# Transformer block: rotary cross-attention, causal self-attention, routed expert feed-forward

A Trainium2 kernel in raw Bass, and a series of changes to it. Each change is traced through the code, then its result is given.

The kernel normalises 512 query rows, projects and rotates them, then streams 16 chunks of 512 keys, writing split keys to `kscr`, values to `vscr` and per-chunk score maxima to `mpart`. A second loop of 64 key blocks reloads `kp` and `vt` through three slots each, exponentiates scores and accumulates the output in PSUM; causal self-attention and a loop over 36 experts follow. The projection, router and expert products are done as three float32r matmuls on high and low parts, mostly built by `split`. Each engine counts its signalled instructions on one semaphore, each `Lane` counts 16 per DMA, and explicit `wait` calls on recorded marks order readers and writers. `barrier()` waits for every engine and lane before a group of buffers is released.

## The inputs

The reference program's inputs, by name, type and shape:

~~~text
x: float32 [1, 512, 512]
ctx_1024: float32 [1, 8192, 512]
itok_BxS_0_4095: int32 [1, 512]
itok_BxS2_1_4095: int32 [1, 8192]
L0_xattn_W_q: float32 [512, 512]
L0_xattn_b_q: float32 [512]
L0_xattn_W_kv: float32 [512, 1024]
L0_xattn_b_kv: float32 [1024]
L0_xattn_W_o: float32 [512, 512]
L0_xattn_b_o: float32 [512]
L0_attn_w_qkv: float32 [512, 1536]
L0_attn_w_o: float32 [512, 512]
L0_attn_log_scale: float32 [16]
L0_ffn_router_w: float32 [32, 512]
L0_ffn_router_bias: float32 [32]
L0_ffn_gate_w: float32 [32, 128, 512]
L0_ffn_up_w: float32 [32, 128, 512]
L0_ffn_down_w: float32 [32, 512, 128]
L0_ffn_sgate_w: float32 [512, 512]
L0_ffn_sup_w: float32 [512, 512]
L0_ffn_sdown_w: float32 [512, 512]
~~~

## The kernel

This version passes the check below.

~~~python
import math
from contextlib import ExitStack
import concourse.bass as bass
from concourse import mybir
F32 = mybir.dt.float32
F32R = mybir.dt.float32r
I32 = mybir.dt.int32
ALU = mybir.AluOpType
ACT = mybir.ActivationFunctionType
AX = mybir.AxisListType.X
T = 512
D = 512
NKEY = 8192
NCH = 16
NE = 36
SCALE = 1.0 / math.sqrt(32.0)
EPS = 1e-5
MAGIC = 12582912.0
INV2PI = 0.15915494309189535
P2A = 6.28125
P2B = 0.0019350051879882812
P2C = 3.019915981956753e-07
HALF_PI = 1.5707963267948966
NEG = -1.0e30
class Engine:
    def __init__(self, e, sem):
        self.e, self.sem, self.n, self.seen = e, sem, 0, {}
    def wait(self, *marks):
        for m in marks:
            if m is None:
                continue
            if isinstance(m, list):
                self.wait(*m)
                continue
            sem, value = m
            if self.seen.get(id(sem), 0) < value:
                self.e.wait_ge(sem, value)
                self.seen[id(sem)] = value
    def sig(self, ins):
        self.n += 1
        ins.then_inc(self.sem, 1)
        return (self.sem, self.n)
    def last(self):
        return (self.sem, self.n) if self.n else None
class Lane:
    def __init__(self, sem):
        self.sem, self.n = sem, 0
    def dma(self, q, out, in_):
        out, in_ = (a.bitcast(F32) if a.dtype == F32R else a for a in (out, in_))
        q.e.dma_start(out, in_).then_inc(self.sem, 16)
        self.n += 16
        return (self.sem, self.n)
def build(nc, A, out):
    top = ExitStack()
    with top:
        def sem(name):
            return top.enter_context(nc.semaphore(name))
        PE = Engine(nc.tensor, sem("pe_done"))
        DV = Engine(nc.vector, sem("dve_done"))
        AC = Engine(nc.scalar, sem("act_done"))
        PL = Engine(nc.gpsimd, sem("pool_done"))
        SP = Engine(nc.sync, sem("sp_done"))
        lanes = []
        def lane(name):
            lanes.append(Lane(sem(name)))
            return lanes[-1]
        def stack():
            st = ExitStack()
            def sb(name, shape, dt=F32):
                return st.enter_context(nc.sbuf_tensor(name, shape, dt))
            return st, sb
        def barrier():
            marks = [x.last() for x in (PE, DV, AC, PL)] + [(l.sem, l.n) for l in lanes if l.n]
            for x in (PE, DV, AC, PL, SP):
                x.wait(marks)
        def split(src, hi, lo, ready, free=None, lo_engine=None):
            AC.wait(ready, free)
            m = AC.sig(nc.scalar.copy(hi, src))
            x = lo_engine or DV
            x.wait(ready, free, m)
            return x.sig(x.e.tensor_tensor(lo, src, hi.bitcast(F32), ALU.subtract))
        def mm3(o, lh, ll, rh, rl, nk, first=True, last=True, between=None):
            for k in range(nk):
                nc.tensor.matmul(o, lh(k), rh(k), start=first and k == 0, stop=False)
                nc.tensor.matmul(o, lh(k), rl(k), start=False, stop=False)
                ins = nc.tensor.matmul(o, ll(k), rh(k), start=False, stop=last and k == nk - 1)
                if between and k < nk - 1:
                    between()
            return ins
        kscr = nc.dram_tensor("kscr", (4, NCH, 2, 128, 512), F32, kind="Internal").ap()
        vscr = nc.dram_tensor("vscr", (NCH, 128, 4, 512), F32, kind="Internal").ap()
        cscr = nc.dram_tensor("cscr", (8, 2, 2, 16, 2, 512), F32, kind="Internal").ap()
        wscr = nc.dram_tensor("wscr", (NE, 512), F32, kind="Internal").ap()
        PS = top.enter_context(nc.psum_tensor("PS", [128, 8, 512], F32))
        base, sbp = stack()
        ident = sbp("ident", [128, 128])
        cst = sbp("cst", [128, 48])
        ones = sbp("ones", [128, 32])
        X = sbp("X", [128, 4, 512])
        st6 = sbp("st6", [128, 4, 6])
        mv = sbp("mv", [128, 4, 2])
        rstd = sbp("rstd", [128, 4])
        epst = sbp("epst", [128, 1])
        l_c = lane("l_const")
        l_a = lane("l_a")
        l_b = lane("l_b")
        l_w = lane("l_w")
        t_const = l_c.dma(SP, ident[:, :], A["c_ident"])
        t_const = l_c.dma(SP, cst[:, :], A["cst"])
        t_x = l_a.dma(SP, X[:, :, :], A["x"].rearrange("o (t p) d -> p (o t) d", p=128))
        t_ones = DV.sig(nc.vector.memset(ones[:, :], 1.0))
        t_eps = DV.sig(nc.vector.memset(epst[:, :], EPS))
        def layernorm_T(src, xn, hT, lT, ready, free=None):
            DV.wait(ready)
            for t in range(4):
                m = DV.sig(nc.vector.bn_stats(st6[:, t, :], src[:, t, :]))
            DV.wait(m)
            for t in range(4):
                m = DV.sig(nc.vector.bn_aggr(mv[:, t, :], st6[:, t, :]))
            AC.wait(m, t_eps)
            m = AC.sig(nc.scalar.activation(rstd[:, :], mv[:, :, 1], ACT.Sqrt, bias=epst[:, 0:1]))
            DV.wait(m)
            m = DV.sig(nc.vector.reciprocal(rstd[:, :], rstd[:, :]))
            DV.wait(m, free)
            norm = []
            for t in range(4):
                norm.append(DV.sig(nc.vector.tensor_scalar(xn[:, t, :], src[:, t, :], mv[:, t, 0:1], rstd[:, t:t + 1],
                                                           ALU.subtract, ALU.mult)))
            return transpose_split(lambda t, c: xn[:, t, c * 128:(c + 1) * 128], hT, lT, norm, free)
        def transpose_split(blk, hT, lT, ready, free=None):
            PE.wait(ready, t_const, free)
            tr = []
            for c in range(4):
                for t in range(4):
                    ins = nc.tensor.transpose(PS[:, c, t * 128:(t + 1) * 128], blk(t, c), ident[:, :])
                tr.append(PE.sig(ins))
            done = []
            for c in range(4):
                done.append(split(PS[:, c, :], hT[:, c, :], lT[:, c, :], tr[c], free))
            return done
        cross, sbc = stack()
        qh = sbc("qh", [128, 4, 512], F32R)
        ql = sbc("ql", [128, 4, 512], F32R)
        mpart = sbc("mpart", [128, 16, 4, NCH])
        s1, sb1 = stack()
        Wh = sb1("Wh", [128, 4, 1024], F32R)
        Wl = sb1("Wl", [128, 4, 1024], F32R)
        Qbd = sb1("Qbd", [128, 16, 512], F32R)
        t_qbd0 = PL.sig(nc.gpsimd.memset(Qbd[:, :, :].bitcast(F32), 0.0))
        p0, sb0 = stack()
        wq = sb0("wq", [128, 4, 512])
        wqh = sb0("wqh", [128, 4, 512], F32R)
        wql = sb0("wql", [128, 4, 512], F32R)
        wkv = sb0("wkv", [128, 4, 1024])
        posi = sb0("posi", [128, 1536], I32)
        ang = sb0("ang", [128, 1536])
        nn = sb0("nn", [128, 1536])
        red = sb0("red", [128, 1536])
        cs3 = sb0("cs3", [128, 3, 1536])
        xn = sb0("xn", [128, 4, 512])
        xh = sb0("xh", [128, 4, 512], F32R)
        xl = sb0("xl", [128, 4, 512], F32R)
        t_wq = l_w.dma(SP, wq[:, :, :], A["wq"].rearrange("(k p) n -> p k n", p=128))
        tp = None
        for b in range(8):
            tp = l_b.dma(AC, posi[16 * b:16 * b + 16, 0:1024],
                         A["pos_k"][0:1, b * 1024:(b + 1) * 1024].to_broadcast([16, 1024]))
        tp = l_b.dma(AC, posi[:, 1024:1536], A["pos_q"].to_broadcast([128, 512]))
        t_wq = l_w.dma(SP, wkv[:, :, :], A["wkv"].rearrange("(k p) n -> p k n", p=128))
        def sincos(a, n_, r, cosv, sinv, ready):
            done = []
            for shift, dst in ((0.0, sinv), (0.25, cosv)):
                DV.wait(ready, done)
                m = DV.sig(nc.vector.tensor_scalar(n_, a, INV2PI, shift, ALU.mult, ALU.add))
                DV.wait(m)
                m = DV.sig(nc.vector.tensor_scalar(n_, n_, MAGIC, MAGIC, ALU.add, ALU.subtract))
                DV.wait(m)
                m = DV.sig(nc.vector.scalar_tensor_tensor(r, n_, -P2A, a, ALU.mult, ALU.add))
                for part in (P2B, P2C):
                    DV.wait(m)
                    m = DV.sig(nc.vector.scalar_tensor_tensor(r, n_, -part, r, ALU.mult, ALU.add))
                if shift:
                    DV.wait(m)
                    m = DV.sig(nc.vector.tensor_scalar(r, r, HALF_PI, None, ALU.add))
                DV.wait(m)
                m = DV.sig(nc.vector.tensor_scalar(r, r, 3.1415925, -3.1415925, ALU.min, ALU.max))
                AC.wait(m)
                done.append(AC.sig(nc.scalar.activation(dst, r, ACT.Sin)))
            return done
        t_q = layernorm_T(X, xn, xh, xl, t_x)
        DV.wait(tp, t_const)
        m = DV.sig(nc.vector.tensor_copy(ang[:, :], posi[:, :]))
        DV.wait(m)
        m = DV.sig(nc.vector.tensor_scalar(ang[:, :], ang[:, :], cst[:, 0:1], None, ALU.mult))
        t_cs = sincos(ang[:, :], nn[:, :], red[:, :], cs3[:, 0, :], cs3[:, 1, :], m)
        DV.wait(t_cs)
        t_neg = DV.sig(nc.vector.tensor_scalar(cs3[:, 2, 0:1024], cs3[:, 1, 0:1024], -1.0, None, ALU.mult))
        t_sgn = DV.sig(nc.vector.tensor_scalar(cs3[:, 2, 1024:1536], cs3[:, 1, 1024:1536], cst[:, 1:2], None, ALU.mult))
        SP.wait(t_cs, t_neg)
        for s in range(2):
            for hf in range(2):
                for t, src in ((0, 0), (1, 2 - s)):
                    t_cscr = l_c.dma(SP, cscr[:, hf, s, :, t, :], cs3[:, src, hf * 512:(hf + 1) * 512])
        t_wqs = split(wq[:, :, :], wqh[:, :, :], wql[:, :, :], t_wq)
        t_wkv = split(wkv[:, :, :], Wh[:, :, :], Wl[:, :, :], t_wq)
        PE.wait(t_q, t_wqs)
        ev = []
        for g in range(4):
            ins = mm3(PS[:, 4 + g, :], lambda k: wqh[:, k, g * 128:(g + 1) * 128], lambda k: wql[:, k, g * 128:(g + 1) * 128],
                      lambda k: xh[:, k, :], lambda k: xl[:, k, :], 4)
            m = PE.sig(ins)
            AC.wait(m)
            if g == 0:
                AC.wait(t_wqs)
            ev.append(AC.sig(nc.scalar.activation(wq[:, g, :], PS[:, 4 + g, :], ACT.Identity, bias=cst[:, 8 + g:9 + g])))
        def swap(q, ln, dst, src):
            for hd in range(4):
                ln.dma(q, dst[32 * hd:32 * hd + 16, :, :], src[32 * hd + 16:32 * hd + 32, :, :])
                m_ = ln.dma(q, dst[32 * hd + 16:32 * hd + 32, :, :], src[32 * hd:32 * hd + 16, :, :])
            return m_
        SP.wait(ev, t_q)
        t_sw = swap(SP, l_b, xn, wq)
        cosq, sinq = cs3[:, 0, 1024:1536], cs3[:, 2, 1024:1536]
        DV.wait(ev, t_cs, t_sgn, t_sw)
        for g in range(4):
            a = DV.sig(nc.vector.tensor_tensor(wq[:, g, :], wq[:, g, :], cosq, ALU.mult))
            b = DV.sig(nc.vector.tensor_tensor(xn[:, g, :], xn[:, g, :], sinq, ALU.mult))
            DV.wait(a, b)
            m = DV.sig(nc.vector.tensor_tensor(wq[:, g, :], wq[:, g, :], xn[:, g, :], ALU.add))
        t_qs = split(wq[:, :, :], qh[:, :, :], ql[:, :, :], m)
        DV.wait(t_qs, t_qbd0)
        for hd in range(4):
            r = slice(32 * hd, 32 * hd + 32)
            t_qbd = DV.sig(nc.vector.tensor_copy(Qbd[r, hd::4, :], qh[r, :, :].bitcast(F32)))
        barrier()
        p0.close()
        s1b, sbx = stack()
        y = [sbx(f"y{i}", [128, 4, 512]) for i in range(1)]
        yh = [sbx(f"yh{i}", [128, 4, 512], F32R) for i in range(2)]
        yl = [sbx(f"yl{i}", [128, 4, 512], F32R) for i in range(2)]
        kr = sbx("kr", [128, 4, 512])
        ks = sbx("ks", [128, 4, 512])
        kh = [sbx(f"kh{i}", [128, 4, 512], F32R) for i in range(2)]
        kl = sbx("kl", [128, 4, 512], F32R)
        vo = [sbx(f"vo{i}", [128, 4, 512]) for i in range(1)]
        cs = [sbx(f"cs{i}", [128, 2, 512]) for i in range(2)]
        l_y = lane("l_y")
        l_cs = [lane(f"l_cs{i}") for i in range(2)]
        l_sw = lane("l_sw")
        l_ko = lane("l_ko")
        l_vo = lane("l_vo")
        yin, yhm, ylm, csm = {}, {}, {}, {}
        k_use, kh_out, kl_out, v_out, rope_done, khm = {}, {}, {}, {}, {}, {}
        maxfree = [None] * 3
        pairs = [0]
        bank = [0, [None, None]]
        def load_y(c):
            if c >= NCH:
                return
            SP.wait(yhm.get(c - 1), ylm.get(c - 1), rope_done.get(c - 2))
            yin[c] = l_y.dma(SP, y[0][:, :, :], A["y"][c].rearrange("p (k n) -> p k n", k=4))
            csm[c] = l_cs[c % 2].dma(SP, cs[c % 2][:, :, :],
                              cscr[c // 2, c % 2].rearrange("s f t n -> (s f) (t n)").rearrange("(r p) m -> r p m", r=1)
                              .to_broadcast([4, 32, 1024]))
        def split_y(c):
            if c >= NCH:
                return
            AC.wait(yin[c], k_use.get(c - 2))
            yhm[c] = AC.sig(nc.scalar.copy(yh[c % 2][:, :, :], y[0][:, :, :]))
            PL.wait(yin[c], k_use.get(c - 2), yhm[c])
            ylm[c] = PL.sig(nc.gpsimd.tensor_tensor(yl[c % 2][:, :, :], y[0][:, :, :], yh[c % 2][:, :, :].bitcast(F32),
                                                    ALU.subtract))
        def max_pair(c, i):
            h, qp = i // 2, i % 2
            g = h // 4
            b = pairs[0] % 3
            pairs[0] += 1
            PE.wait(khm[c], maxfree[b])
            for t in range(2):
                qt = 2 * qp + t
                ins = nc.tensor.matmul(PS[:, 2 * b + t, :], Qbd[:, h, qt * 128:(qt + 1) * 128], kh[c % 2][:, g, :],
                                       start=True, stop=True)
            m = PE.sig(ins)
            DV.wait(m)
            maxfree[b] = DV.sig(nc.vector.tensor_reduce(mpart[:, h, 2 * qp:2 * qp + 2, c], PS[:, 2 * b:2 * b + 2, :],
                                                        AX, ALU.max))
            return m
        max_last = {}
        load_y(0)
        split_y(0)
        load_y(1)
        for c in range(NCH + 1):
            todo = [(c - 1, i) for i in range(32)] if c >= 1 else []
            kev = []
            if c < NCH:
                split_y(c + 1)
                for u in range(8):
                    b = bank[0] % 2
                    bank[0] += 1
                    PE.wait(yhm[c], ylm[c], bank[1][b])
                    H, L = yh[c % 2], yl[c % 2]
                    def between():
                        if todo:
                            max_last[c - 1] = max_pair(*todo.pop(0))
                    if u < 4:
                        ins = mm3(PS[:, 6 + b, :], lambda k: Wh[:, k, u * 128:(u + 1) * 128],
                                  lambda k: Wl[:, k, u * 128:(u + 1) * 128], lambda k: H[:, k, :], lambda k: L[:, k, :], 4,
                                  between=between)
                    else:
                        j = u - 4
                        ins = mm3(PS[:, 6 + b, :], lambda k: H[:, k, j * 128:(j + 1) * 128],
                                  lambda k: L[:, k, j * 128:(j + 1) * 128], lambda k: Wh[:, k, 512:1024],
                                  lambda k: Wl[:, k, 512:1024], 4, between=between)
                    m = PE.sig(ins)
                    k_use[c] = m
                    AC.wait(m)
                    if u < 4:
                        AC.wait(rope_done.get(c - 1))
                        m = AC.sig(nc.scalar.activation(kr[:, u, :], PS[:, 6 + b, :], ACT.Identity,
                                                        bias=cst[:, 12 + u:13 + u]))
                        kev.append(m)
                    else:
                        AC.wait(v_out.get(c - 1))
                        m = AC.sig(nc.scalar.copy(vo[0][:, u - 4, :], PS[:, 6 + b, :]))
                        vlast = m
                    bank[1][b] = m
                    if u == 3:
                        SP.wait(kev)
                        t_sw = swap(SP, l_sw, ks, kr)
                        PL.wait(kev, csm[c])
                        cosb = cs[c % 2][:, 0, :]
                        sinb = cs[c % 2][:, 1, :]
                        PL.wait(t_sw)
                        for g in range(4):
                            a = PL.sig(nc.gpsimd.tensor_tensor(kr[:, g, :], kr[:, g, :], cosb, ALU.mult))
                            b_ = PL.sig(nc.gpsimd.tensor_tensor(ks[:, g, :], ks[:, g, :], sinb, ALU.mult))
                        PL.wait(a, b_)
                        t_rope = PL.sig(nc.gpsimd.tensor_tensor(kr[:, :, :], kr[:, :, :], ks[:, :, :], ALU.add))
                    between()
                SP.wait(vlast)
                v_out[c] = l_vo.dma(SP, vscr[c], vo[0][:, :, :])
                AC.wait(t_rope, max_last.get(c - 2), kh_out.get(c - 2))
                khm[c] = AC.sig(nc.scalar.copy(kh[c % 2][:, :, :], kr[:, :, :]))
                PL.wait(khm[c], kl_out.get(c - 1))
                rope_done[c] = PL.sig(nc.gpsimd.tensor_tensor(kl[:, :, :], kr[:, :, :], kh[c % 2][:, :, :].bitcast(F32),
                                                              ALU.subtract))
                load_y(c + 2)
                SP.wait(khm[c])
                kh_out[c] = l_ko.dma(SP, kscr[:, c, 0].rearrange("g p n -> p g n"), kh[c % 2][:, :, :])
                SP.wait(rope_done[c])
                kl_out[c] = l_ko.dma(SP, kscr[:, c, 1].rearrange("g p n -> p g n"), kl[:, :, :])
                kh_out[c] = kl_out[c]
            else:
                for x in todo:
                    max_pair(*x)
        barrier()
        s1b.close()
        s1.close()
        s2, sb2 = stack()
        OTh = sbc("OTh", [128, 4, 512], F32R)
        OTl = sbc("OTl", [128, 4, 512], F32R)
        Qs = sb2("Qs", [128, 16, 512], F32R)
        nm = sb2("nm", [128, 16, 4])
        nmT = sb2("nmT", [16, 512], F32R)
        kp = [sb2(f"kp{i}", [128, 4, 512], F32R) for i in range(3)]
        vt = [sb2(f"vt{i}", [128, 4, 128]) for i in range(3)]
        P = [sb2(f"P{i}", [128, 4, 512]) for i in range(4)]
        acc = [sb2(f"acc{i}", [128, 4, 512]) for i in range(2)]
        rec = sb2("rec", [128, 512])
        on = sb2("on", [128, 512])
        l_q = lane("l_q")
        l_k = [lane(f"l_k{i}") for i in range(3)]
        l_v = [lane(f"l_v{i}") for i in range(3)]
        def stack_rows(q, ln, dst, parts):
            for i, src in enumerate(parts):
                for hd in range(4):
                    m_ = ln.dma(q, dst[32 * i:32 * i + 32, hd::4, :], src[32 * hd:32 * hd + 32, :, :])
            return m_
        t_qst = stack_rows(SP, l_q, Qs, (qh, ql, qh))
        m = DV.sig(nc.vector.tensor_reduce(nm[:, :, :], mpart[:, :, :, :], AX, ALU.max, negate=True))
        PE.wait(m)
        for qt in range(4):
            ins = nc.tensor.transpose(PS[0:16, 0, qt * 128:(qt + 1) * 128], nm[:, :, qt], ident[:, :])
        m = PE.sig(ins)
        AC.wait(m)
        t_nmT = AC.sig(nc.scalar.copy(nmT[:, :], PS[0:16, 0, :]))
        SP.wait(t_nmT)
        t_qst = l_q.dma(SP, Qs[96:97, :, :], nmT[:, :])
        for i in range(3):
            t_k1 = PL.sig(nc.gpsimd.memset(kp[i][96:97, :, :].bitcast(F32), 1.0))
        NB = 4 * NCH
        kin, vin, qk_use, pv_use = {}, {}, {}, {}
        def load_k(n):
            if n >= NB:
                return
            g, c = n // NCH, n % NCH
            i = n % 3
            SP.wait(pv_use.get(n - 3), qk_use.get(n - 3))
            for r, hl in ((0, 0), (1, 0), (2, 1)):
                kin[n] = l_k[i].dma(SP, kp[i][32 * r:32 * r + 32, :, :], kscr[g, c, hl].rearrange("(h d) n -> d h n", h=4))
            vin[n] = l_v[i].dma(SP, vt[i][:, :, :], vscr[c][:, :, g * 128:(g + 1) * 128])
        for n in range(2):
            load_k(n)
        spfree = [t_nmT, None, None]
        npair = 0
        Pfree = {}
        expm = {}
        accm = {}
        O, DEN = PS[:, 6, :], PS[:, 7, :]
        ofree = None
        LAG = 2
        total = NB * 4
        PE.wait(t_qst, t_k1, t_ones)
        accw = [None, None]
        def on_pe(kt):
            return kt % 8 == 7
        for s in range(total + LAG):
            if s < total:
                n, j = s // 4, s % 4
                g, kt = s // 64, s % 64
                if j == 2:
                    load_k(n + 2)
                PE.wait(kin[n])
                for pr in range(2):
                    b = npair % 3
                    npair += 1
                    PE.wait(spfree[b])
                    for i in range(2):
                        hd = 2 * pr + i
                        ins = nc.tensor.matmul(PS[:, 2 * b + i, :], kp[n % 3][0:97, hd, j * 128:(j + 1) * 128],
                                               Qs[0:97, 4 * g + hd, :], start=True, stop=True)
                    m = PE.sig(ins)
                    if j == 3:
                        qk_use[n] = m
                    AC.wait(m, Pfree.get(s - 4), accm.get(s - 4))
                    expm[s, pr] = spfree[b] = AC.sig(nc.scalar.activation(
                        P[s % 4][:, 2 * pr:2 * pr + 2, :], PS[:, 2 * b:2 * b + 2, :], ACT.Exp, scale=SCALE))
                if not on_pe(kt):
                    a = acc[g % 2]
                    DV.wait(expm[s, 0], expm[s, 1])
                    if kt == 0:
                        DV.wait(accw[g % 2])
                        accm[s] = DV.sig(nc.vector.tensor_copy(a[:, :, :], P[s % 4][:, :, :]))
                    else:
                        DV.wait(DV.last())
                        accm[s] = DV.sig(nc.vector.tensor_tensor(a[:, :, :], a[:, :, :], P[s % 4][:, :, :], ALU.add))
                    acclast = accm[s]
            if s >= LAG:
                z = s - LAG
                n, j = z // 4, z % 4
                g, kt = z // 64, z % 64
                PE.wait(vin[n], expm[z, 0], expm[z, 1])
                if kt == 0:
                    PE.wait(ofree)
                for hd in range(4):
                    ins = nc.tensor.matmul(PS[32 * hd:32 * hd + 32, 6, :], vt[n % 3][:, j, 32 * hd:32 * hd + 32],
                                           P[z % 4][:, hd, :], start=kt == 0, stop=kt == 63)
                if on_pe(kt):
                    for hd in range(4):
                        ins = nc.tensor.matmul(PS[32 * hd:32 * hd + 32, 7, :], ones[:, :], P[z % 4][:, hd, :],
                                               start=kt == 7, stop=False)
                Pfree[z] = pv_use[n] = PE.sig(ins)
                if kt == 63:
                    PE.wait(accm[64 * g + 62])
                    for hd in range(4):
                        ins = nc.tensor.matmul(PS[32 * hd:32 * hd + 32, 7, :], ones[:, :], acc[g % 2][:, hd, :],
                                               start=False, stop=True)
                    accw[g % 2] = m = PE.sig(ins)
                    DV.wait(m)
                    m = DV.sig(nc.vector.reciprocal(rec[:, :], DEN))
                    DV.wait(m)
                    ofree = m = DV.sig(nc.vector.tensor_tensor(on[:, :], O, rec[:, :], ALU.mult))
                    DV.wait(m)
                    m = DV.sig(nc.vector.tensor_scalar(on[:, :], on[:, :], cst[:, 16 + g:17 + g], None, ALU.add))
                    DV.wait(m)
                    m = DV.sig(nc.vector.tensor_copy(OTh[:, g, :], on[:, :]))
                    DV.wait(m)
                    t_ot = DV.sig(nc.vector.tensor_tensor(OTl[:, g, :], on[:, :], OTh[:, g, :].bitcast(F32), ALU.subtract))
        barrier()
        s2.close()
        p3, sb3 = stack()
        def project(wname, OH, OL, extra, tagn):
            st, sbq = stack()
            w = sbq(f"w{tagn}", [128, 4, 512])
            wh = sbq(f"wh{tagn}", [128, 4, 512], F32R)
            wl = sbq(f"wl{tagn}", [128, 4, 512], F32R)
            t = l_w.dma(SP, w[:, :, :], A[wname].rearrange("(k p) n -> p k n", p=128))
            tb = None
            if extra is not None:
                bo = sbq(f"bo{tagn}", [128, 512])
                tb = l_c.dma(SP, bo[:, :], A[extra].to_broadcast([128, 512]))
            PE.wait(split(w[:, :, :], wh[:, :, :], wl[:, :, :], t))
            for qt in range(4):
                ins = mm3(PS[:, qt, :], lambda k: OH[:, k, qt * 128:(qt + 1) * 128], lambda k: OL[:, k, qt * 128:(qt + 1) * 128],
                          lambda k: wh[:, k, :], lambda k: wl[:, k, :], 4)
                m_ = PE.sig(ins)
                DV.wait(m_)
                m_ = DV.sig(nc.vector.tensor_tensor(X[:, qt, :], X[:, qt, :], PS[:, qt, :], ALU.add))
                if extra is not None:
                    DV.wait(m_, tb)
                    m_ = DV.sig(nc.vector.tensor_tensor(X[:, qt, :], X[:, qt, :], bo[:, :], ALU.add))
            return st, m_
        st, t_x = project("wo_x", OTh, OTl, "b_o", "x")
        barrier()
        st.close()
        cross.close()
        sa, sbs = stack()
        cs2 = sbs("cs2", [128, 2, 4, 512])
        sx, sby = stack()
        ang2 = sby("ang2", [128, 4, 512])
        n2 = sby("n2", [128, 4, 512])
        r2 = sby("r2", [128, 4, 512])
        ex = sby("ex", [128, 4])
        m = AC.sig(nc.scalar.activation(ex[:, :], cst[:, 4:8], ACT.Exp))
        t_i = l_a.dma(SP, n2[:, 0, :], A["c_pos"].to_broadcast([128, 512]))
        DV.wait(t_i)
        a = DV.sig(nc.vector.tensor_scalar(r2[:, 0, :], n2[:, 0, :], cst[:, 2:3], None, ALU.mult))
        DV.wait(a, m)
        for g in range(4):
            m = DV.sig(nc.vector.tensor_scalar(ang2[:, g, :], r2[:, 0, :], ex[:, g:g + 1], None, ALU.mult))
        t2 = sincos(ang2[:, :, :], n2[:, :, :], r2[:, :, :], cs2[:, 0, :, :], cs2[:, 1, :, :], m)
        DV.wait(t2)
        t_cs2 = DV.sig(nc.vector.tensor_scalar(cs2[:, 1, :, :], cs2[:, 1, :, :], cst[:, 1:2], None, ALU.mult))
        barrier()
        sx.close()
        sy, sbz = stack()
        QK = [sbz(f"QK{i}", [128, 16, 512], F32R) for i in range(2)]
        V2 = sbz("V2", [128, 4, 512])
        mask = sbz("mask", [128, 128])
        sz, sbw = stack()
        xn2 = sbw("xn2", [128, 4, 512])
        xh2 = sbw("xh2", [128, 4, 512], F32R)
        xl2 = sbw("xl2", [128, 4, 512], F32R)
        w3 = sbw("w3", [128, 4, 512])
        w3h = sbw("w3h", [128, 4, 512], F32R)
        w3l = sbw("w3l", [128, 4, 512], F32R)
        qk = sbw("qk", [128, 4, 512])
        qkh = sbw("qkh", [128, 4, 512], F32R)
        qkl = sbw("qkl", [128, 4, 512], F32R)
        t_mask = l_c.dma(SP, mask[:, :], A["c_mask"])
        t_xT = layernorm_T(X, xn2, xh2, xl2, t_x)
        use = None
        qks = None
        for part in range(3):
            SP.wait(use)
            t = l_w.dma(SP, w3[:, :, :], A["w_qkv"].rearrange("(k p) n -> p k n", p=128)[:, :, part * 512:(part + 1) * 512])
            t = split(w3[:, :, :], w3h[:, :, :], w3l[:, :, :], t, use)
            PE.wait(t, t_xT)
            evs = []
            for u in range(4):
                PE.wait(use)
                o = PS[:, 4 + u, :]
                if part < 2:
                    ins = mm3(o, lambda k: w3h[:, k, u * 128:(u + 1) * 128], lambda k: w3l[:, k, u * 128:(u + 1) * 128],
                              lambda k: xh2[:, k, :], lambda k: xl2[:, k, :], 4)
                else:
                    ins = mm3(o, lambda k: xh2[:, k, u * 128:(u + 1) * 128], lambda k: xl2[:, k, u * 128:(u + 1) * 128],
                              lambda k: w3h[:, k, :], lambda k: w3l[:, k, :], 4)
                m = PE.sig(ins)
                AC.wait(m, qks)
                evs.append(AC.sig(nc.scalar.copy((qk if part < 2 else V2)[:, u, :], o)))
            use = [m] + evs
            if part < 2:
                SP.wait(evs, qks)
                t = swap(SP, l_b, xn2, qk)
                DV.wait(t, evs, t_cs2)
                a = DV.sig(nc.vector.tensor_tensor(qk[:, :, :], qk[:, :, :], cs2[:, 0, :, :], ALU.mult))
                b = DV.sig(nc.vector.tensor_tensor(xn2[:, :, :], xn2[:, :, :], cs2[:, 1, :, :], ALU.mult))
                DV.wait(a, b)
                m = DV.sig(nc.vector.tensor_tensor(qk[:, :, :], qk[:, :, :], xn2[:, :, :], ALU.add))
                m = split(qk[:, :, :], qkh[:, :, :], qkl[:, :, :], m, qks)
                SP.wait(m)
                t_st = stack_rows(SP, l_q, QK[part], (qkh, qkl, qkh) if part == 0 else (qkh, qkh, qkl))
                qks = [m, t_st]
        barrier()
        sz.close()
        s4, sb4 = stack()
        Pm = [sb4(f"Pm{i}", [128, 512]) for i in range(3)]
        PT = [sb4(f"PT{i}", [128, 4, 128]) for i in range(3)]
        mx = sb4("mx", [128, 64])
        nb = sb4("nb", [128, 64])
        sm = sb4("sm", [128, 4, 16])
        ri = sb4("ri", [128, 4, 16])
        at = sb4("at", [128, 4, 512])
        units = [(qt, h) for qt in range(4) for h in range(16)]
        mk = {}
        t_at = []
        for s in range(len(units) + 2):
            if s < len(units):
                qt, h = units[s]
                w = 128 * (qt + 1)
                S_ = PS[:, s % 3, 0:w]
                PE.wait(mk.get(("e", s - 3)))
                m = PE.sig(nc.tensor.matmul(S_, QK[0][0:96, h, qt * 128:(qt + 1) * 128], QK[1][0:96, h, 0:w],
                                            start=True, stop=True))
                DV.wait(m, t_mask)
                dg = PS[:, s % 3, w - 128:w]
                m = DV.sig(nc.vector.tensor_tensor(dg, dg, mask[:, :], ALU.add))
                DV.wait(m)
                m = DV.sig(nc.vector.tensor_reduce(mx[:, s:s + 1], S_, AX, ALU.max))
                DV.wait(m)
                m = DV.sig(nc.vector.tensor_scalar(nb[:, s:s + 1], mx[:, s:s + 1], -SCALE, None, ALU.mult))
                AC.wait(m, mk.get(("t", s - 3)))
                mk["e", s] = AC.sig(nc.scalar.activation(Pm[s % 3][:, 0:w], S_, ACT.Exp, bias=nb[:, s:s + 1], scale=SCALE,
                                                         accum_out=sm[:, qt, h:h + 1]))
            if 1 <= s < len(units) + 1:
                z = s - 1
                qt, h = units[z]
                PE.wait(mk["e", z], mk.get(("c", z - 3)))
                for j in range(qt + 1):
                    ins = nc.tensor.transpose(PS[:, 3 + z % 3, j * 128:(j + 1) * 128], Pm[z % 3][:, j * 128:(j + 1) * 128],
                                              ident[:, :])
                mk["t", z] = PE.sig(ins)
                x, cp = (AC, nc.scalar.copy) if z % 2 else (DV, nc.vector.tensor_copy)
                x.wait(mk["t", z], mk.get(("v", z - 3)))
                mk["c", z] = x.sig(cp(PT[z % 3][:, 0:qt + 1, :],
                                      PS[:, 3 + z % 3, 0:128 * (qt + 1)].rearrange("p (j n) -> p j n", n=128)))
            if s >= 2:
                z = s - 2
                qt, h = units[z]
                o = PS[:, 6 + qt % 2, h * 32:(h + 1) * 32]
                PE.wait(mk["c", z])
                if h == 0 and qt >= 2:
                    PE.wait(t_at[qt - 2])
                for j in range(qt + 1):
                    ins = nc.tensor.matmul(o, PT[z % 3][:, j, :], V2[:, j, h * 32:(h + 1) * 32], start=j == 0, stop=j == qt)
                mk["v", z] = m = PE.sig(ins)
                if h == 15:
                    DV.wait(m, mk["e", z])
                    m = DV.sig(nc.vector.reciprocal(ri[:, qt, :], sm[:, qt, :]))
                    DV.wait(m)
                    t_at.append(DV.sig(nc.vector.tensor_tensor(
                        at[:, qt, :].rearrange("p (h d) -> p h d", d=32),
                        PS[:, 6 + qt % 2, :].rearrange("p (h d) -> p h d", d=32),
                        ri[:, qt, :].rearrange("p (h o) -> p h o", o=1).to_broadcast([128, 16, 32]), ALU.mult)))
        barrier()
        OT2h = sb4("OT2h", [128, 4, 512], F32R)
        OT2l = sb4("OT2l", [128, 4, 512], F32R)
        t = transpose_split(lambda t_, c: at[:, t_, c * 128:(c + 1) * 128], OT2h, OT2l, t_at)
        PE.wait(t)
        st, t_x = project("w_o", OT2h, OT2l, None, "s")
        barrier()
        st.close()
        s4.close()
        sy.close()
        sa.close()
        p3.close()
        me, sbm = stack()
        xh3 = sbm("xh3", [128, 4, 512], F32R)
        xl3 = sbm("xl3", [128, 4, 512], F32R)
        xn3 = sbm("xn3", [128, 4, 512])
        rw = sbm("rw", [128, 4, 32])
        rwh = sbm("rwh", [128, 4, 32], F32R)
        rwl = sbm("rwl", [128, 4, 32], F32R)
        rb = sbm("rb", [128, 32])
        lg = sbm("lg", [128, 4, 32])
        sc = sbm("sc", [128, 4, 32])
        m8 = sbm("m8", [128, 4, 8])
        col = sbm("col", [128, 4, 4])
        rp = sbm("rp", [128, 4, 32])
        wT = sbm("wT", [NE, 512])
        t_rw = l_w.dma(SP, rw[:, :, :], A["router_w"].rearrange("(k p) n -> p k n", p=128))
        t_rw = l_w.dma(SP, rb[:, :], A["router_b"].to_broadcast([128, 32]))
        t_xT = layernorm_T(X, xn3, xh3, xl3, t_x)
        t_wT0 = PL.sig(nc.gpsimd.memset(wT[:, :], 1.0))
        PE.wait(split(rw[:, :, :], rwh[:, :, :], rwl[:, :, :], t_rw), t_xT)
        for t in range(4):
            ins = mm3(PS[:, 4, t * 32:(t + 1) * 32], lambda k: xh3[:, k, t * 128:(t + 1) * 128],
                      lambda k: xl3[:, k, t * 128:(t + 1) * 128], lambda k: rwh[:, k, :], lambda k: rwl[:, k, :], 4)
        m = PE.sig(ins)
        DV.wait(m)
        for t in range(4):
            m = DV.sig(nc.vector.tensor_tensor(lg[:, t, :], PS[:, 4, t * 32:(t + 1) * 32], rb[:, :], ALU.add))
        DV.wait(m)
        m = DV.sig(nc.vector.tensor_reduce(col[:, :, 0], lg[:, :, :], AX, ALU.max, negate=True))
        AC.wait(m)
        for t in range(4):
            m = AC.sig(nc.scalar.activation(sc[:, t, :], lg[:, t, :], ACT.Exp, bias=col[:, t, 0:1],
                                            accum_out=col[:, t, 1:2]))
        DV.wait(m)
        m = DV.sig(nc.vector.reciprocal(col[:, :, 2], col[:, :, 1]))
        DV.wait(m)
        for t in range(4):
            m = DV.sig(nc.vector.tensor_scalar(sc[:, t, :], sc[:, t, :], col[:, t, 2:3], None, ALU.mult))
        DV.wait(m)
        for t in range(4):
            m = DV.sig(nc.vector.max(m8[:, t, :], sc[:, t, :]))
        DV.wait(m)
        m = DV.sig(nc.vector.tensor_reduce(col[:, :, 3], m8[:, :, 0:4], AX, ALU.add))
        DV.wait(m)
        m = DV.sig(nc.vector.tensor_scalar(col[:, :, 3], col[:, :, 3], 1e-12, None, ALU.max))
        DV.wait(m)
        m = DV.sig(nc.vector.reciprocal(col[:, :, 1], col[:, :, 3]))
        m = DV.sig(nc.vector.memset(m8[:, :, 4:8], -1.0))
        DV.wait(m)
        for t in range(4):
            m = DV.sig(nc.vector.match_replace(rp[:, t, :], m8[:, t, :], sc[:, t, :], -2.0))
        DV.wait(m)
        m = DV.sig(nc.vector.tensor_scalar(rp[:, :, :], rp[:, :, :], -2.0, None, ALU.is_equal))
        DV.wait(m)
        m = DV.sig(nc.vector.tensor_tensor(rp[:, :, :], rp[:, :, :], sc[:, :, :], ALU.mult))
        DV.wait(m)
        for t in range(4):
            m = DV.sig(nc.vector.tensor_scalar(rp[:, t, :], rp[:, t, :], col[:, t, 1:2], None, ALU.mult))
        PE.wait(m)
        for t in range(4):
            ins = nc.tensor.transpose(PS[0:32, 5, t * 128:(t + 1) * 128], rp[:, t, :], ident[:, :])
        m = PE.sig(ins)
        AC.wait(m, t_wT0)
        m = AC.sig(nc.scalar.copy(wT[0:32, :], PS[0:32, 5, :]))
        SP.wait(m)
        t_ws = l_c.dma(SP, wscr, wT[:, :])
        barrier()
        W = [sbm(f"We{i}", [128, 1536]) for i in range(3)]
        Eh = [sbm(f"Eh{i}", [128, 1536], F32R) for i in range(3)]
        El = [sbm(f"El{i}", [128, 1536], F32R) for i in range(3)]
        wb = [sbm(f"wb{i}", [128, 512]) for i in range(3)]
        sg = [sbm(f"sg{i}", [128, 512]) for i in range(2)]
        hf_ = [sbm(f"hf{i}", [128, 512]) for i in range(2)]
        hh = [sbm(f"hh{i}", [128, 512], F32R) for i in range(2)]
        hl_ = [sbm(f"hl{i}", [128, 512], F32R) for i in range(2)]
        l_e = [lane(f"l_e{i}") for i in range(3)]
        win, es, gu, dn, hm, sgm, um = {}, {}, {}, {}, {}, {}, {}
        def load_e(e):
            if e >= NE:
                return
            SP.wait(es.get(e - 3), hm.get(e - 3))
            l_e[e % 3].dma(SP, W[e % 3][:, :], A["w_e"][e])
            win[e] = l_e[e % 3].dma(SP, wb[e % 3][:, :], wscr[e:e + 1, :].to_broadcast([128, 512]))
        def split_e(e):
            if e < NE:
                es[e] = split(W[e % 3][:, :], Eh[e % 3][:, :], El[e % 3][:, :], win[e], dn.get(e - 3), PL)
        for e in range(3):
            load_e(e)
        split_e(0)
        for e in range(NE + 1):
            if e < NE:
                split_e(e + 1)
                H, L = Eh[e % 3], El[e % 3]
                PE.wait(es[e])
                marks = []
                for i in range(2):
                    PE.wait(um.get(e - 2))
                    ins = mm3(PS[:, 4 + 2 * (e % 2) + i, :],
                              lambda k: H[:, i * 512 + k * 128:i * 512 + (k + 1) * 128],
                              lambda k: L[:, i * 512 + k * 128:i * 512 + (k + 1) * 128],
                              lambda k: xh3[:, k, :], lambda k: xl3[:, k, :], 4)
                    marks.append(PE.sig(ins))
                G, U = PS[:, 4 + 2 * (e % 2), :], PS[:, 5 + 2 * (e % 2), :]
                AC.wait(marks[0], hm.get(e - 2))
                sgm[e] = AC.sig(nc.scalar.activation(sg[e % 2][:, :], G, ACT.Silu))
                DV.wait(sgm[e], marks[1], hm.get(e - 2))
                um[e] = m = DV.sig(nc.vector.tensor_tensor(hf_[e % 2][:, :], sg[e % 2][:, :], U, ALU.mult))
                DV.wait(m, win[e])
                m = DV.sig(nc.vector.tensor_tensor(hf_[e % 2][:, :], hf_[e % 2][:, :], wb[e % 3][:, :], ALU.mult))
                hm[e] = split(hf_[e % 2][:, :], hh[e % 2][:, :], hl_[e % 2][:, :], m, dn.get(e - 2))
                load_e(e + 3)
            if e >= 1:
                z = e - 1
                PE.wait(hm[z])
                H, L = Eh[z % 3][:, 1024:1536], El[z % 3][:, 1024:1536]
                for t in range(4):
                    ins = mm3(PS[:, t, :], lambda k: hh[z % 2][:, t * 128:(t + 1) * 128],
                              lambda k: hl_[z % 2][:, t * 128:(t + 1) * 128], lambda k: H, lambda k: L, 1,
                              first=z == 0, last=z == NE - 1)
                dn[z] = PE.sig(ins)
        DV.wait(dn[NE - 1])
        for t in range(4):
            m = DV.sig(nc.vector.tensor_tensor(X[:, t, :], X[:, t, :], PS[:, t, :], ALU.add))
        SP.wait(m)
        l_out = lane("l_out")
        t_out = l_out.dma(SP, out.rearrange("o (t p) d -> p (o t) d", p=128), X[:, :, :])
        SP.wait([(l.sem, l.n) for l in lanes if l.n])
        me.close()
        base.close()
INV_FREQ = None
def kernel(**inputs):
    import numpy as np
    import concourse.bacc as _bacc
    from concourse import mybir as _mybir
    from concourse.bass_utils import run_bass_kernel_spmd as _run
    I = {k: np.asarray(v) for k, v in inputs.items()}
    f = np.float32
    ar = {}
    ar["x"] = I["x"]
    ar["y"] = np.ascontiguousarray(I["ctx_1024"][0].reshape(NCH, 512, 4, 128).transpose(0, 3, 2, 1)).reshape(NCH, 128, 2048)
    ar["pos_q"] = I["itok_BxS_0_4095"]
    ar["pos_k"] = I["itok_BxS2_1_4095"]
    ar["wq"] = I["L0_xattn_W_q"]
    ar["wkv"] = I["L0_xattn_W_kv"]
    ar["wo_x"] = I["L0_xattn_W_o"]
    ar["b_o"] = I["L0_xattn_b_o"].reshape(1, 512)
    perm = np.concatenate([h * 32 + np.concatenate([np.arange(0, 32, 2), np.arange(1, 32, 2)]) for h in range(16)])
    cols = np.concatenate([perm, 512 + perm, 1024 + np.arange(512)])
    ar["w_qkv"] = np.ascontiguousarray(I["L0_attn_w_qkv"][:, cols])
    ar["w_o"] = I["L0_attn_w_o"]
    invf = (f(1.0) / np.power(f(10000.0), np.arange(0, 32, 2, dtype=f) / f(32))).astype(f)
    gam = np.array((14.134725142, 21.022039639, 25.01085758, 30.424876126, 32.935061588, 37.586178159, 40.918719012,
                    43.327073281, 48.005150881, 49.773832478, 52.970321478, 56.446247697, 59.347044003, 60.831778525,
                    65.112544048, 67.079810529), dtype=f)
    inv2 = (f(1.0) / (gam / gam[0])).astype(f)
    p = np.arange(128)
    cst = np.zeros((128, 48), f)
    cst[:, 0] = invf[p % 16]
    cst[:, 1] = np.where((p // 16) % 2 == 0, -1.0, 1.0)
    cst[:, 2] = inv2[p % 16]
    for g in range(4):
        cst[:, 4 + g] = I["L0_attn_log_scale"][4 * g + p // 32]
        cst[:, 8 + g] = I["L0_xattn_b_q"][128 * g + p]
        cst[:, 12 + g] = I["L0_xattn_b_kv"][128 * g + p]
        cst[:, 16 + g] = I["L0_xattn_b_kv"][512 + 128 * g + p]
    ar["cst"] = cst
    ar["c_ident"] = np.eye(128, dtype=f)
    ar["c_pos"] = np.arange(512, dtype=f).reshape(1, 512)
    ar["c_mask"] = np.where(p[None, :] <= p[:, None], 0.0, NEG).astype(f)
    ar["router_w"] = np.ascontiguousarray(I["L0_ffn_router_w"].T)
    ar["router_b"] = I["L0_ffn_router_bias"].reshape(1, 32)
    gate = np.concatenate([I["L0_ffn_gate_w"], I["L0_ffn_sgate_w"].reshape(4, 128, 512)])
    up = np.concatenate([I["L0_ffn_up_w"], I["L0_ffn_sup_w"].reshape(4, 128, 512)])
    down = np.concatenate([I["L0_ffn_down_w"].transpose(0, 2, 1),
                           I["L0_ffn_sdown_w"].reshape(512, 4, 128).transpose(1, 2, 0)])
    w_e = np.empty((NE, 128, 1536), f)
    w_e[:, :, 0:512] = gate.reshape(NE, 128, 4, 128).transpose(0, 3, 2, 1).reshape(NE, 128, 512)
    w_e[:, :, 512:1024] = up.reshape(NE, 128, 4, 128).transpose(0, 3, 2, 1).reshape(NE, 128, 512)
    w_e[:, :, 1024:1536] = down
    ar["w_e"] = w_e
    nc = _bacc.Bacc("TRN2", target_bir_lowering=False, num_devices=1)
    feed, A = {}, {}
    for name, a in ar.items():
        a = np.ascontiguousarray(a)
        feed["in_" + name] = a
        A[name] = nc.dram_tensor("in_" + name, a.shape, _mybir.dt.from_np(a.dtype), kind="ExternalInput").ap()
    out = nc.dram_tensor("out_0", (1, 512, 512), _mybir.dt.float32, kind="ExternalOutput").ap()
    build(nc, A, out)
    r = _run(nc, [feed], core_ids=[0])
    return r.results[0]["out_0"]
~~~

## The check

Each version is built for the chip and then run in the instruction-level simulator with its race detector on. The run must end, and the outputs must be finite and agree with the reference within bounds. A version can fail by a data race (a PSUM bank conflict among them), a semaphore race, a deadlock, NaN or inf, wrong values, a read of memory that it has not written, or a refusal by the build. The simulator fills memory that was never written with NaN and refuses most reads of bytes that still belong to an earlier tile.

## Change 1, to the kernel above

~~~diff
--- before.py
+++ after.py
@@ -245,7 +245,7 @@
         vo = [sbx(f"vo{i}", [128, 4, 512]) for i in range(1)]
         cs = [sbx(f"cs{i}", [128, 2, 512]) for i in range(2)]
         l_y = lane("l_y")
-        l_cs = [lane(f"l_cs{i}") for i in range(2)]
+        l_cs = lane("l_cs")
         l_sw = lane("l_sw")
         l_ko = lane("l_ko")
         l_vo = lane("l_vo")
@@ -259,9 +259,9 @@
                 return
             SP.wait(yhm.get(c - 1), ylm.get(c - 1), rope_done.get(c - 2))
             yin[c] = l_y.dma(SP, y[0][:, :, :], A["y"][c].rearrange("p (k n) -> p k n", k=4))
-            csm[c] = l_cs[c % 2].dma(SP, cs[c % 2][:, :, :],
-                              cscr[c // 2, c % 2].rearrange("s f t n -> (s f) (t n)").rearrange("(r p) m -> r p m", r=1)
-                              .to_broadcast([4, 32, 1024]))
+            for r in range(4):
+                csm[c] = l_cs.dma(SP, cs[c % 2][32 * r:32 * r + 32, :, :],
+                                  cscr[c // 2, c % 2].rearrange("s f t n -> (s f) t n"))
         def split_y(c):
             if c >= NCH:
                 return
~~~

The change replaces the two alternating `l_cs` lanes with one lane and loads each `cs` buffer by four 32-partition DMAs instead of one broadcast DMA. Two things are to be checked: whether the value in `csm[c]` can be reached on `l_cs` only after all of chunk `c`'s loads have landed, and whether the four slices fill all 128 partitions of `cs` in the layout the rope reads.

`load_y(c)` puts four DMAs of 16 on `l_cs`, so `csm[c]` is `64 * (c + 1)`. Each has a slowest dimension of 32 on both sides, hence k = 16, and every increment comes from an engine behind its own data. Chunk `c + 1` may be in flight too. Before `PL.wait(kev, csm[c])`, however, Pool has waited for `yin[c + 1]` inside `split_y(c + 1)`. That 128-partition load also uses 16 engines and is issued on SP after chunk `c`'s four. The Trainium skill's page "DMA: Bandwidth & Descriptors" states that an engine's increment lands only after all its earlier writes. So chunk `c` has landed and supplied its own count. Chunk 15 has no successor: 1024 needs all 64 loads.

`cscr[c // 2, c % 2]` has dimensions 2, 16, 2, 512, and merging `s` and `f` gives 32 rows. Slices starting at 0, 32, 64 and 96 cover 128 partitions, one copy per head, with `t` = 0 read as `cosb` and `t` = 1 as `sinb`. `rope_done.get(c - 2)` holds back each reload.

Verdict: it passes the check.

Result: the version passed the check.

## Change 2, on top of change 1

~~~diff
--- before.py
+++ after.py
@@ -84,11 +84,9 @@
                 nc.tensor.matmul(o, lh(k), rh(k), start=first and k == 0, stop=False)
                 nc.tensor.matmul(o, lh(k), rl(k), start=False, stop=False)
                 ins = nc.tensor.matmul(o, ll(k), rh(k), start=False, stop=last and k == nk - 1)
-                if between and k < nk - 1:
-                    between()
             return ins
         kscr = nc.dram_tensor("kscr", (4, NCH, 2, 128, 512), F32, kind="Internal").ap()
-        vscr = nc.dram_tensor("vscr", (NCH, 128, 4, 512), F32, kind="Internal").ap()
+        vscr = nc.dram_tensor("vscr", (4, NCH, 128, 4, 128), F32, kind="Internal").ap()
         cscr = nc.dram_tensor("cscr", (8, 2, 2, 16, 2, 512), F32, kind="Internal").ap()
         wscr = nc.dram_tensor("wscr", (NE, 512), F32, kind="Internal").ap()
         PS = top.enter_context(nc.psum_tensor("PS", [128, 8, 512], F32))
@@ -200,7 +198,8 @@
         for s in range(2):
             for hf in range(2):
                 for t, src in ((0, 0), (1, 2 - s)):
-                    t_cscr = l_c.dma(SP, cscr[:, hf, s, :, t, :], cs3[:, src, hf * 512:(hf + 1) * 512])
+                    for b in range(8):
+                        t_cscr = l_c.dma(SP, cscr[b, hf, s, :, t, :], cs3[16 * b:16 * b + 16, src, hf * 512:(hf + 1) * 512])
         t_wqs = split(wq[:, :, :], wqh[:, :, :], wql[:, :, :], t_wq)
         t_wkv = split(wkv[:, :, :], Wh[:, :, :], Wl[:, :, :], t_wq)
         PE.wait(t_q, t_wqs)
@@ -299,18 +298,14 @@
                     bank[0] += 1
                     PE.wait(yhm[c], ylm[c], bank[1][b])
                     H, L = yh[c % 2], yl[c % 2]
-                    def between():
-                        if todo:
-                            max_last[c - 1] = max_pair(*todo.pop(0))
                     if u < 4:
                         ins = mm3(PS[:, 6 + b, :], lambda k: Wh[:, k, u * 128:(u + 1) * 128],
-                                  lambda k: Wl[:, k, u * 128:(u + 1) * 128], lambda k: H[:, k, :], lambda k: L[:, k, :], 4,
-                                  between=between)
+                                  lambda k: Wl[:, k, u * 128:(u + 1) * 128], lambda k: H[:, k, :], lambda k: L[:, k, :], 4)
                     else:
                         j = u - 4
                         ins = mm3(PS[:, 6 + b, :], lambda k: H[:, k, j * 128:(j + 1) * 128],
                                   lambda k: L[:, k, j * 128:(j + 1) * 128], lambda k: Wh[:, k, 512:1024],
-                                  lambda k: Wl[:, k, 512:1024], 4, between=between)
+                                  lambda k: Wl[:, k, 512:1024], 4)
                     m = PE.sig(ins)
                     k_use[c] = m
                     AC.wait(m)
@@ -330,15 +325,20 @@
                         PL.wait(kev, csm[c])
                         cosb = cs[c % 2][:, 0, :]
                         sinb = cs[c % 2][:, 1, :]
+                        for g in range(4):
+                            a = PL.sig(nc.gpsimd.tensor_tensor(kr[:, g, :], kr[:, g, :], cosb, ALU.mult)) if 0 else None
                         PL.wait(t_sw)
                         for g in range(4):
                             a = PL.sig(nc.gpsimd.tensor_tensor(kr[:, g, :], kr[:, g, :], cosb, ALU.mult))
                             b_ = PL.sig(nc.gpsimd.tensor_tensor(ks[:, g, :], ks[:, g, :], sinb, ALU.mult))
                         PL.wait(a, b_)
                         t_rope = PL.sig(nc.gpsimd.tensor_tensor(kr[:, :, :], kr[:, :, :], ks[:, :, :], ALU.add))
-                    between()
+                    for _ in range(4):
+                        if todo:
+                            max_last[c - 1] = max_pair(*todo.pop(0))
                 SP.wait(vlast)
-                v_out[c] = l_vo.dma(SP, vscr[c], vo[0][:, :, :])
+                for g in range(4):
+                    v_out[c] = l_vo.dma(SP, vscr[g, c], vo[0][:, :, g * 128:(g + 1) * 128])
                 AC.wait(t_rope, max_last.get(c - 2), kh_out.get(c - 2))
                 khm[c] = AC.sig(nc.scalar.copy(kh[c % 2][:, :, :], kr[:, :, :]))
                 PL.wait(khm[c], kl_out.get(c - 1))
@@ -398,7 +398,7 @@
             SP.wait(pv_use.get(n - 3), qk_use.get(n - 3))
             for r, hl in ((0, 0), (1, 0), (2, 1)):
                 kin[n] = l_k[i].dma(SP, kp[i][32 * r:32 * r + 32, :, :], kscr[g, c, hl].rearrange("(h d) n -> d h n", h=4))
-            vin[n] = l_v[i].dma(SP, vt[i][:, :, :], vscr[c][:, :, g * 128:(g + 1) * 128])
+            vin[n] = l_v[i].dma(SP, vt[i][:, :, :], vscr[g, c])
         for n in range(2):
             load_k(n)
         spfree = [t_nmT, None, None]
~~~

The change issues the `max_pair` calls in fours after each unit, stores `vscr` by head group, and writes `cscr` in 16-partition pieces. Two things are to be checked: whether all 32 pairs of a chunk are issued before `kh` is rewritten, and whether the four `l_vo` stores put each slice of `vo` where `load_k` reads it and complete before `vo` is overwritten.

After each of the eight units, `for _ in range(4)` pops four entries, so 8 × 4 = 32 empties `todo` in iterations 1 to 15. Iteration 16 issues chunk 15's 32 pairs in the `else` loop. `max_last[c - 1]` therefore ends as the mark of the last pair. The copy into `kh[c % 2]` waits for `max_last.get(c - 2)`, set during iteration `c - 1`, so every matmul that reads the old `kh` is counted.

Store `g` moves `vo[0][:, :, g * 128:(g + 1) * 128]` to `vscr[g, c]`, shape 128 × 4 × 128, which `load_k` copies whole into `vt[i]`. The four stores make `v_out[c]` equal `64 * (c + 1)`. The next chunk's copies into `vo` wait for that value, and further stores are issued only after `SP.wait(vlast)`, so no later store can lend an increment.

Each `cscr` piece sends partition `16 * b + f` to row `f` of block `b`, and `barrier()` waits for all of `l_c`. The multiply under `if 0 else None` issues nothing.

Verdict: it passes the check.

Result: the version passed the check.

## Change 3, to the kernel above

~~~diff
--- before.py
+++ after.py
@@ -245,7 +245,7 @@
         vo = [sbx(f"vo{i}", [128, 4, 512]) for i in range(1)]
         cs = [sbx(f"cs{i}", [128, 2, 512]) for i in range(2)]
         l_y = lane("l_y")
-        l_cs = [lane(f"l_cs{i}") for i in range(2)]
+        l_cs = lane("l_cs")
         l_sw = lane("l_sw")
         l_ko = lane("l_ko")
         l_vo = lane("l_vo")
@@ -259,7 +259,7 @@
                 return
             SP.wait(yhm.get(c - 1), ylm.get(c - 1), rope_done.get(c - 2))
             yin[c] = l_y.dma(SP, y[0][:, :, :], A["y"][c].rearrange("p (k n) -> p k n", k=4))
-            csm[c] = l_cs[c % 2].dma(SP, cs[c % 2][:, :, :],
+            csm[c] = l_cs.dma(SP, cs[c % 2][:, :, :],
                               cscr[c // 2, c % 2].rearrange("s f t n -> (s f) (t n)").rearrange("(r p) m -> r p m", r=1)
                               .to_broadcast([4, 32, 1024]))
         def split_y(c):
~~~

The change replaces the two alternating `l_cs` lanes with one lane shared by both `cs` buffers, keeping the single broadcast DMA per chunk. Two things are to be checked: whether reaching `csm[c]` on the shared semaphore proves that chunk `c`'s own load has landed while another may be in flight, and whether each `cs` buffer is reloaded only after the rope that reads it has finished.

`load_y(0)` and `load_y(1)` each put one DMA on `l_cs`, giving `csm[0]` = 16 and `csm[1]` = 32. Between them SP waits for `yhm[0]` and `ylm[0]`, which follow `yin[0]` on `l_y`; nothing there waits for the first `cs` load. The source's slowest dimension is the 4 of `to_broadcast([4, 32, 1024])`, so k = 4. The Trainium skill's page "DMA: Bandwidth & Descriptors" states that the issuing sequencer then writes the other 12 increments at once, without waiting for data. Two issued loads give 24 with nothing landed, so `PL.wait(kev, csm[0])`, a wait for 16, can be met by either load. The shared semaphore does not identify chunk 0: a semaphore race. On a chip the bytes would be present, because Pool has already waited for `yin[1]`, whose 16 engines increment only after their earlier writes.

`load_y(c + 2)` waits for `rope_done[c]`, a Pool subtraction issued after `khm[c]`, which follows `t_rope` and both multiplies. Each buffer is reloaded only after its readers.

Verdict: it fails with a semaphore race.

Result: the version failed with a semaphore race.

~~~text
SemaphoreRace: Pool (I-420) waits for semaphore $110 l_cs >= 16, which can be met by SP (I-328) (incremented it to 16) and also by SP (I-337) (incremented it to 32): on hardware the wait may pass after either.
~~~

## Change 4, to the kernel above

~~~diff
--- before.py
+++ after.py
@@ -200,7 +200,8 @@
         for s in range(2):
             for hf in range(2):
                 for t, src in ((0, 0), (1, 2 - s)):
-                    t_cscr = l_c.dma(SP, cscr[:, hf, s, :, t, :], cs3[:, src, hf * 512:(hf + 1) * 512])
+                    for b in range(8):
+                        t_cscr = l_c.dma(SP, cscr[b, hf, s, :, t, :], cs3[16 * b:16 * b + 16, src, hf * 512:(hf + 1) * 512])
         t_wqs = split(wq[:, :, :], wqh[:, :, :], wql[:, :, :], t_wq)
         t_wkv = split(wkv[:, :, :], Wh[:, :, :], Wl[:, :, :], t_wq)
         PE.wait(t_q, t_wqs)
~~~

The change splits each store of `cs3` into `cscr` into eight DMAs, one for each group of 16 partitions. Two things are to be checked: whether partitions `16 * b` to `16 * b + 15` of `cs3` hold the values that `cscr[b]` must receive, and whether every store counted on `l_c` has landed before `cs3` is released and `load_y` reads `cscr`.

`posi[16 * b:16 * b + 16, 0:1024]` receives key positions `b * 1024` onward, and `cst[:, 0]` holds `invf[p % 16]`. Partition `16 * b + f` of `cs3` is therefore frequency `f` of block `b`. The piece for `b` sends these 16 rows, columns `hf * 512` to `(hf + 1) * 512`, to `cscr[b, hf, s, :, t, :]`, whose row index is `f`. `load_y` reads `cscr[c // 2, c % 2]`, positions from `512 * c`, which is the same block and half. `SP.wait(t_cs, t_neg)` precedes all pieces, so cosine, sine and negated sine are written.

The loops issue 2 × 2 × 2 × 8 = 64 DMAs, 1024 increments, which with the 32 of the two constant loads bring `l_c` to 1056. Later writes to `cs3` before release touch only columns 1024 to 1536, by `t_sgn`. `barrier()` makes every engine, SP included, wait for the full `l.n` of each lane, a total that no subset of the stores can reach. `p0.close()` and `load_y(0)` come after it, so all pieces have landed by then.

Verdict: it passes the check.

Result: the version passed the check.

## Change 5, on top of change 2

~~~diff
--- before.py
+++ after.py
@@ -46,7 +46,6 @@
     def __init__(self, sem):
         self.sem, self.n = sem, 0
     def dma(self, q, out, in_):
-        out, in_ = (a.bitcast(F32) if a.dtype == F32R else a for a in (out, in_))
         q.e.dma_start(out, in_).then_inc(self.sem, 16)
         self.n += 16
         return (self.sem, self.n)
@@ -79,13 +78,13 @@
             x = lo_engine or DV
             x.wait(ready, free, m)
             return x.sig(x.e.tensor_tensor(lo, src, hi.bitcast(F32), ALU.subtract))
-        def mm3(o, lh, ll, rh, rl, nk, first=True, last=True, between=None):
+        def mm3(o, lh, ll, rh, rl, nk, first=True, last=True):
             for k in range(nk):
                 nc.tensor.matmul(o, lh(k), rh(k), start=first and k == 0, stop=False)
                 nc.tensor.matmul(o, lh(k), rl(k), start=False, stop=False)
                 ins = nc.tensor.matmul(o, ll(k), rh(k), start=False, stop=last and k == nk - 1)
             return ins
-        kscr = nc.dram_tensor("kscr", (4, NCH, 2, 128, 512), F32, kind="Internal").ap()
+        kscr = nc.dram_tensor("kscr", (4, NCH, 2, 128, 512), F32R, kind="Internal").ap()
         vscr = nc.dram_tensor("vscr", (4, NCH, 128, 4, 128), F32, kind="Internal").ap()
         cscr = nc.dram_tensor("cscr", (8, 2, 2, 16, 2, 512), F32, kind="Internal").ap()
         wscr = nc.dram_tensor("wscr", (NE, 512), F32, kind="Internal").ap()
@@ -418,7 +417,7 @@
             if s < total:
                 n, j = s // 4, s % 4
                 g, kt = s // 64, s % 64
-                if j == 2:
+                if j == 0:
                     load_k(n + 2)
                 PE.wait(kin[n])
                 for pr in range(2):
@@ -712,8 +711,8 @@
         t_ws = l_c.dma(SP, wscr, wT[:, :])
         barrier()
         W = [sbm(f"We{i}", [128, 1536]) for i in range(3)]
-        Eh = [sbm(f"Eh{i}", [128, 1536], F32R) for i in range(3)]
-        El = [sbm(f"El{i}", [128, 1536], F32R) for i in range(3)]
+        Eh = [sbm(f"Eh{i}", [128, 1536], F32R) for i in range(2)]
+        El = [sbm(f"El{i}", [128, 1536], F32R) for i in range(2)]
         wb = [sbm(f"wb{i}", [128, 512]) for i in range(3)]
         sg = [sbm(f"sg{i}", [128, 512]) for i in range(2)]
         hf_ = [sbm(f"hf{i}", [128, 512]) for i in range(2)]
@@ -729,14 +728,14 @@
             win[e] = l_e[e % 3].dma(SP, wb[e % 3][:, :], wscr[e:e + 1, :].to_broadcast([128, 512]))
         def split_e(e):
             if e < NE:
-                es[e] = split(W[e % 3][:, :], Eh[e % 3][:, :], El[e % 3][:, :], win[e], dn.get(e - 3), PL)
+                es[e] = split(W[e % 3][:, :], Eh[e % 2][:, :], El[e % 2][:, :], win[e], dn.get(e - 2), PL)
         for e in range(3):
             load_e(e)
         split_e(0)
         for e in range(NE + 1):
             if e < NE:
                 split_e(e + 1)
-                H, L = Eh[e % 3], El[e % 3]
+                H, L = Eh[e % 2], El[e % 2]
                 PE.wait(es[e])
                 marks = []
                 for i in range(2):
@@ -758,7 +757,7 @@
             if e >= 1:
                 z = e - 1
                 PE.wait(hm[z])
-                H, L = Eh[z % 3][:, 1024:1536], El[z % 3][:, 1024:1536]
+                H, L = Eh[z % 2][:, 1024:1536], El[z % 2][:, 1024:1536]
                 for t in range(4):
                     ins = mm3(PS[:, t, :], lambda k: hh[z % 2][:, t * 128:(t + 1) * 128],
                               lambda k: hl_[z % 2][:, t * 128:(t + 1) * 128], lambda k: H, lambda k: L, 1,
~~~

The change drops the F32 bitcast in `Lane.dma`, makes `kscr` F32R, calls `load_k` at `j == 0`, and cuts `Eh` and `El` to two buffers. Two things are to be checked: whether F32R-to-F32R DMAs on the SP queue are accepted by the build, and whether rewrites of `vt` by `load_k` and of `Eh`/`El` by `split_e` wait for the last matmul reading the old contents.

`Lane.dma` now passes its access patterns unchanged, and `kscr` is F32R, as is `kh`. The `kh_out[c]` line calls `l_ko.dma(SP, ...)`, so an F32R destination is written from the SP queue. The Trainium skill's page "DMA: Bandwidth & Descriptors" states that a float32r source is read as float32, so a float32r destination always casts, and that only GpSimd may cast during a DMA. Equal dtypes on both sides do not help. Every earlier DMA moves F32 or I32, so this store in chunk 0 is the first offender, and the build refuses it.

Two later faults are not reached, because building stops at that line. With `j == 0`, `load_k(n + 2)` runs at `s = 4n`, when the lag of two has issued block `n - 1` only through `j` = 1. `pv_use` therefore misses two readers of the same `vt` slot. `split_e(e + 1)` asks for `dn.get(e - 1)`, but that entry is set at the bottom of iteration `e`, after the call. It gets None, so nothing makes the rewrite of `Eh` and `El` wait for the down matmuls of expert `e - 1`.

Verdict: the build refuses it.

Result: the version was refused by the build.

~~~text
ValueError: only gpsimd can initiate dmas that cast (dtypes that differ, or float32r to float32r), but attempted to cast in_=AP(tensor=SBTensorHandle(name='kh0', shape=VecI64([128, 4, 512]), dtype=dt.float32r, base_partition=0, manual_sbuf_range=None, manual_base_name=None, donated_from=None), offset=0, ap=[[2048, 128], [512, 4], [1, 512]], const_val=None, runtime_checks=(), dep_tracking_offset=None) to out=AP(tensor=DRamTensorHandle(name='kscr', shape=VecI64([4, 16, 2, 128, 512]), dtype=dt.float32r, base_partition=0, manual_sbuf_range=None, manual_base_name=None, donated_from=None), offset=0, ap=[[512, 128], [2097152, 4], [1, 512]], const_val=None, runtime_checks=(), dep_tracking_offset=None)
  line 833, in kernel: build(nc, A, out)
[cut]
~~~
